# A change to a kernel

A Trainium2 kernel in raw Bass. Each change is traced through the code before it is run; then its result is given, and at the end why.

## The inputs

From the reference program:

~~~python
kernel_name = 'mk_early_fusion_d2_tok_img512_r4_6f2d3e'
~~~

The reference program's inputs, by name, type and shape:

~~~text
x: float32 [32, 1, 128, 128]
txt: float32 [32, 77, 128]
L0_tok_W1_w: float32 [128, 256]
L0_tok_W1_b: float32 [128]
L0_tok_W1_sw: float32 [128, 256]
L0_tok_W1_sb: float32 [128]
L0_tok_W2_w: float32 [128, 256]
L0_tok_W2_b: float32 [128]
L0_tok_W2_sw: float32 [128, 256]
L0_tok_W2_sb: float32 [128]
L0_tok_W3_w: float32 [128, 128]
L0_tok_W3_b: float32 [128]
L0_tok_eps_in1: float32 [256]
L0_tok_eps_out1: float32 [128]
L0_tok_eps_in2: float32 [256]
L0_tok_eps_out2: float32 [128]
L0_attn_w_qkv: float32 [384, 128]
L0_attn_w_proj: float32 [128, 128]
L0_attn_b_proj: float32 [128]
L0_ffn_gfc1_w: float32 [128, 128]
L0_ffn_gfc1_b: float32 [128]
L0_ffn_gfc2_w: float32 [8, 128]
L0_ffn_gfc2_b: float32 [8]
L0_ffn_W1: float32 [512, 128]
L0_ffn_b1: float32 [512]
L0_ffn_W2: float32 [128, 512]
L0_ffn_b2: float32 [128]
L0_ffn_ln_g: float32 [128]
L0_ffn_ln_b: float32 [128]
L0_ffn_tv_W1: float32 [8, 512, 128]
L0_ffn_tv_b1: float32 [8, 512]
L0_ffn_tv_W2: float32 [8, 128, 512]
L0_ffn_tv_b2: float32 [8, 128]
L0_ffn_tv_ln_g: float32 [8, 128]
L0_ffn_tv_ln_b: float32 [8, 128]
L1_attn_Wq: float32 [128, 128]
L1_attn_bq: float32 [128]
L1_attn_Wk: float32 [128, 128]
L1_attn_bk: float32 [128]
L1_attn_Wv: float32 [128, 128]
L1_attn_bv: float32 [128]
L1_attn_Wp: float32 [128, 128]
L1_attn_bp: float32 [128]
L1_ffn_gate_w: float32 [8, 128]
L1_ffn_biases: float32 [8]
L1_ffn_w1: float32 [8, 128, 256]
L1_ffn_w3: float32 [8, 128, 256]
L1_ffn_w2: float32 [8, 256, 128]
L1_ffn_sw1: float32 [128, 256]
L1_ffn_sw3: float32 [128, 256]
L1_ffn_sw2: float32 [256, 128]
~~~

## The kernel

This version passes the check below. Parts that the changes do not touch are left out, as marked.

~~~python
from contextlib import ExitStack
import concourse.bass as bass
from concourse import mybir
P = 128
B, NP_, NT, D = 32, 64, 77, 128
N = NP_ + NT
T = B * N
NTAIL = N - P
CH = 376
NCH = T // CH
SUB = 94
NSUB = CH // SUB
H, HD = 8, 16
KC = 40
HT = H * NTAIL
E = 8
F = 512
HID = 256
FW = F + 5
GB = 2 * N
LN_EPS = 1e-5
LN_MERGE = 0.03
BIG = 3.0e38
ALU = mybir.AluOpType
ACT = mybir.ActivationFunctionType
AX = mybir.AxisListType.X
F32 = mybir.dt.float32
F32R = mybir.dt.float32r
CONST = {}
# ... lines 30 to 35 left out
NCONST = _at
VECS = ["W1_b", "W1_sb", "W2_b", "W2_sb", "eps_out1", "eps_out2", "W3_b", "b_proj", "gfc1_b", "b2",
        "ln_g", "ln_b", "bq", "bk", "bv", "bp", "b1n", "b2n", "eo1", "eo2", "lng", "lnb", "bpn",
        "eps", "tmp0", "tmp1"]
VEC = {n: i for i, n in enumerate(VECS)}
SLOT = {n: i for i, n in enumerate(["W3", "gfc1", "proj", "v0", "Wq", "Wk", "Wv", "Wp",
                                    "n1a", "n1b", "n2a", "n2b", "gfc2", "gate", "tvg", "tvs"])}
UN = 2 * (E + 1)
ORDER = [E] + list(range(E))
PHASES = ["ln1", "attn0", "ln2", "ffn", "lnf", "lna", "attn1", "lnm", "moe"]
NORMS = ["ln1", "ln2", "lnf", "lna", "lnm"]
def is_known(u):
    return isinstance(u, int)
def reuse(eng, sem, u, depth):
    if is_known(u):
        if u >= depth:
            eng.wait_ge(sem, u - depth + 1)
    else:
        eng.wait_ge(sem, u - depth + 1)
def reuse3(eng, sem, u):
    if not is_known(u) or u >= 2:
        eng.wait_ge(sem, u * 3 - 3)
def run_steps(eng, units, lag, body, head):
    total = units + lag
    rounds = (units - head) // 2
    for t in range(head):
        body(t, t % 2)
    with eng.Fori(0, rounds) as i:
        for r in range(2):
            body(i * 2 + (head + r), r)
    for t in range(head + 2 * rounds, total):
        body(t, t % 2)
def live(t, k, units):
    return not is_known(t) or 0 <= t - k < units
def early_fusion(nc, x, txt, tok, attn0, ffn, attn1, moe, const, out, stop=99):
    with ExitStack() as ctx:
        def sb(name, shape, dt=F32, scope=None):
            return (scope or ctx).enter_context(nc.sbuf_tensor(name, shape, dt))
        sems = {}
        def S(name):
            if name not in sems:
                sems[name] = ctx.enter_context(nc.semaphore(name))
            return sems[name]
        ps = [ctx.enter_context(nc.psum_tensor(f"ps{i}", [P, 512], F32)) for i in range(2)]
        ps3a = ctx.enter_context(nc.psum_tensor("ps3a", [P, 3, 512], F32))
        ps3b = ctx.enter_context(nc.psum_tensor("ps3b", [P, 3, 512], F32))
        bank = [ps[0][:, :], ps[1][:, :]] + [ps3a[:, i, :] for i in range(3)] + [ps3b[:, i, :] for i in range(3)]
        hT = sb("hT", [P, T])
        xn = sb("xn", [P, T])
# ... lines 85 to 90 left out
        arena = sb("arena", [P, B * FW + B * F], scope=early)
        def C(name, rows=P):
            a, n = CONST[name]
            return cst[0:rows, a:a + n]
        def V(name, rows=P):
            return vec[0:rows, VEC[name]:VEC[name] + 1]
        def W(name):
            return wT[:, SLOT[name], :]
        used = [0]
        def take(n):
            a = used[0]
            used[0] += n
            assert used[0] <= arena.shape[1], used[0]
            return arena[:, a:a + n]
# ... lines 105 to 107 left out
        xT = take(2 * 2048).rearrange("p (k n) -> p k n", k=2)
# ... lines 109 to 138 left out
        wparts = sb("wparts", [P, 2, 3 * (E + 1) * HID], F32R)
        ln_late = sb("ln_late", [P, 4, CH])
        middle = ctx.enter_context(ExitStack())
        wraw_e = sb("wraw_e", [P, 3 * (E + 1) * HID], scope=middle)
# ... lines 143 to 146 left out
        arena = sb("arena1", [P, 13000], scope=middle)
# ... lines 148 to 186 left out
        m_o = sb("m_o", [P, NSUB, D])
        def expert(part, kind, e, k):
            at = (kind * (E + 1) + e) * HID + k * P
            return wparts[:, part, at:at + P]
        def chunk(buf, c, n=CH):
            return buf[:, bass.ds(c * n, n)]
        def sample(buf, b):
            return buf[:, bass.ds(b * N, N)]
        def meet(eng, phase):
            eng.drain().then_inc(S("phases_met"), 1)
            eng.wait_ge(S("phases_met"), 5 * (PHASES.index(phase) + 1))
        def merged_dst(w, c, s):
            if w == 0:
                return w1m[:, :, 0:F].rearrange("p b (j g) -> p g j b", j=8)[:, bass.ds(c * 8 + 2 * s, 2)]
            v = w2m[:, :, :].rearrange("p b (k j g) -> p g k j b", k=4, j=8)
            return v[:, bass.ds(c * 2 + s // 2, 1), 2 * (s % 2):2 * (s % 2) + 2].rearrange("p a k j b -> p (a k) j b")
        def gate_hidden(t):
            return hbuf[:, t % 4 // 2, 2 * (t % 2):2 * (t % 2) + 2, :]
        def merged_bias(b, k):
            return w1m[:, bass.ds(b, 1), F + k]
# ... lines 207 to 219 left out
        X0, X1, TEXT = range(0, 6), range(6, 12), range(12, 20)
        block = ctx.enter_context(nc.Block())
        @block.sync
        def _(sp):
# ... lines 224 to 245 left out
            for k in range(2):
                sp.dma_start(wqk[:, k, :], attn0["w_qkv"][128 * k:128 * k + 128]).then_inc(S("vec_in"), 16)
            for n, a in {"b_proj": attn0["b_proj"], "gfc1_b": ffn["gfc1_b"], "b2": ffn["b2"], "ln_g": ffn["ln_g"],
                         "ln_b": ffn["ln_b"], "bq": attn1["bq"], "bk": attn1["bk"], "bv": attn1["bv"], "bp": attn1["bp"]}.items():
                sp.dma_start(V(n), a.unsqueeze(1)).then_inc(S("vec_in"), 16)
            sp.dma_start(cst[0:KC, first:], const[0:KC, first:]).then_inc(S("select_in"), 16)
            sp.dma_start(tvb[0:E, 0:F], ffn["tv_b1"]).then_inc(S("tvb_in"), 16)
            sp.dma_start(tvb[0:E, F:F + D], ffn["tv_b2"]).then_inc(S("tvb_in"), 16)
            sp.dma_start(tvb[E:E + 1, 0:F], ffn["b1"].unsqueeze(0)).then_inc(S("tvb_in"), 16)
            sp.dma_start(tvb[E:E + 1, F:F + D], ffn["b2"].unsqueeze(0)).then_inc(S("tvb_in"), 16)
            sp.wait_ge(S("g9_ones"), 1)
            sp.dma_start(g9[0:E, B:B + 1], ffn["gfc2_b"].unsqueeze(1)).then_inc(S("g9_in"), 16)
            for ph in ("ln1", "attn0", "ln2", "ffn"):
                meet(sp, ph)
            for w, (tv, base) in enumerate((("tv_W1", "W1"), ("tv_W2", "W2")) if stop > 4 else ()):
                tvr = ffn[tv].rearrange("e (j g) c -> (e j) (g c)", j=8)
                bsr = ffn[base].rearrange("(j g) c -> j (g c)", j=8)
                def load(n, r):
                    if not (is_known(n) and n == 0):
                        sp.wait_ge(S("mg_mm"), n * 8 + (4 * r - 4))
                    at = (n * 2 + (r - 8 * w)) * 1024
                    sp.dma_start(tvc[0:64, r, :], tvr[:, bass.ds(at, 1024)]).then_inc(S(f"tv_in{r}"), 16)
                    sp.dma_start(tvc[64:72, r, :], bsr[:, bass.ds(at, 1024)]).then_inc(S(f"tv_in{r}"), 16)
                if w == 0:
                    load(0, 0)
                    load(0, 1)
                with sp.Fori(1 if w == 0 else 4, 4 if w == 0 else 8) as n:
                    for r in range(2):
                        load(n, r)
            meet(sp, "lnf")
            for i, (dst, src) in enumerate(((m_w1, "w1"), (m_w3, "w3"))):
                sp.dma_start(dst[:, 0:E, :], moe[src].rearrange("e d h -> d e h")).then_inc(S(f"moe_in{i}"), 16)
                sp.dma_start(dst[:, E, :], moe["s" + src]).then_inc(S(f"moe_in{i}"), 16)
            for k in range(2):
                sp.dma_start(m_w2[:, 0:E, k, :], moe["w2"].rearrange("e (k h) d -> k h e d", k=2)[k]).then_inc(S("moe_in2"), 16)
                sp.dma_start(m_w2[:, E, k, :], moe["sw2"].rearrange("(k h) d -> k h d", k=2)[k]).then_inc(S("moe_in2"), 16)
            meet(sp, "lna")
            for ph in ("attn1", "lnm"):
                meet(sp, ph)
            sp.dma_start(m_bias[0:SUB, :], moe["biases"].unsqueeze(0).to_broadcast([SUB, E])).then_inc(S("bias_in"), 16)
            meet(sp, "moe")
            o = out.rearrange("b n d -> (b n) d").rearrange("(c s p) d -> c p s d", s=NSUB, p=SUB)
            if stop > 8:
                sp.sem_inc(S("stored"), 16)
                with sp.Fori(0, NCH) as c:
                    sp.wait_ge(S("out_copied"), c + 1)
                    sp.dma_start(o[bass.ds(c, 1)].rearrange("a p s d -> (a p) s d"), m_o[0:SUB]).then_inc(S("stored"), 16)
                sp.wait_ge(S("stored"), 16 * (NCH + 1))
            else:
                for n, v in (("tvb_in", 64), ("g9_in", 16), ("moe_in0", 32), ("moe_in1", 32), ("moe_in2", 64), ("bias_in", 16), ("select_in", 16)):
                    sp.wait_ge(S(n), v)
                sp.dma_start(out.rearrange("b n d -> (b n d)").rearrange("(p t) -> p t", p=P), hT[:, :]).then_inc(S("stored"), 16)
                sp.wait_ge(S("stored"), 16)
        def route_pe(pe, t, done):
            if 0 <= t - 1 < NCH:
                pe.wait_ge(S("r_sc"), t)
                if t >= 2:
                    pe.wait_ge(S("r_s"), t - 1)
                for s in range(NSUB):
                    mm = pe.transpose(bank[7][0:SUB, s * E:(s + 1) * E], m_sc[0:E, (t - 1) % 2, s * SUB:(s + 1) * SUB], ident[0:E, 0:E])
                mm.then_inc(S("r_tr"), 1)
            if 0 <= t < NCH:
                pe.wait_ge(S("ln_out"), done + t + 1)
                pe.matmul(bank[6][0:E, 0:CH], W("gate")[:, 0:E], chunk(xn, t), start=True, stop=True).then_inc(S("r_mm"), 1)
        def route_act(act, t):
            if 0 <= t < NCH:
                act.wait_ge(S("r_mm"), t + 1)
                if t >= 2:
                    act.wait_ge(S("r_tr"), t - 1)
                act.copy(m_sc[0:E, t % 2, :], bank[6][0:E, 0:CH]).then_inc(S("r_sc"), 1)
        def route_dve(dve, t):
            if 0 <= t < NCH:
                dve.wait_ge(S("r_tr"), t + 1)
                dve.tensor_copy(m_s[0:SUB, t * NSUB:(t + 1) * NSUB, :], bank[7][0:SUB, 0:NSUB * E].rearrange("p (s e) -> p s e", e=E)).then_inc(S("r_s"), 1)
        def ln_pe(pe, name):
            done = NCH * NORMS.index(name)
            ln_a = ln_early if name in ("ln1", "ln2") else ln_late
            src = xn if name == "lnf" else hT
            def body(t, r):
                if live(t, 0, NCH):
                    if t >= 4:
                        pe.wait_ge(S("ln_out"), t + (done - 3))
                    pe.matmul(bank[r][:, 0:CH], C("centre"), chunk(src, t), start=True, stop=True).then_inc(S("ln_cen"), 1)
                if live(t, 2, NCH):
                    q = (r - 2) % 4
                    pe.wait_ge(S("ln_sq"), t + (done - 1))
                    if t >= 4:
                        pe.wait_ge(S("ln_var_read"), t + (done - 3))
                    pe.matmul(bank[4 + q % 2][:, 0:CH], C("average"), ln_a[:, q, :], start=True, stop=True).then_inc(S("ln_var"), 1)
            for t in range(NCH + 2):
                body(t, t % 4)
                if name == "lnm":
                    route_pe(pe, t - 4, done)
            if name == "lnm":
                for t in range(NCH - 2, NCH + 1):
                    route_pe(pe, t, done)
        def ln_act(act, name):
            done = NCH * NORMS.index(name)
            ln_a = ln_early if name in ("ln1", "ln2") else ln_late
            def body(t, r):
                if live(t, 0, NCH):
                    act.wait_ge(S("ln_cen"), t + (done + 1))
                    if t >= 4:
                        act.wait_ge(S("ln_out"), t + (done - 3))
                    act.activation(ln_a[:, r, :], bank[r][:, 0:CH], ACT.Square).then_inc(S("ln_sq"), 1)
                if live(t, 2, NCH):
                    q = (r - 2) % 4
                    act.wait_ge(S("ln_var"), t + (done - 1))
                    act.activation(ln_a[:, q, :], bank[4 + q % 2][:, 0:CH], ACT.Ln, bias=V("eps")).then_inc(S("ln_var_read"), 1)
                    act.wait_ge(S("ln_var_read"), t + (done - 1))
                    act.activation(ln_a[:, q, :], ln_a[:, q, :], ACT.Exp, scale=-0.5).then_inc(S("ln_rs"), 1)
            for t in range(NCH + 2):
                body(t, t % 4)
                if name == "lnm":
                    route_act(act, t - 4)
            if name == "lnm":
                for t in range(NCH - 2, NCH):
                    route_act(act, t)
        def ln_dve(dve, name):
            done = NCH * NORMS.index(name)
            ln_a = ln_early if name in ("ln1", "ln2") else ln_late
            def body(t, r):
                dve.wait_ge(S("ln_rs"), t + (done + 1))
                dve.tensor_tensor(chunk(xn, t), bank[r][:, 0:CH], ln_a[:, r, :], ALU.mult).then_inc(S("ln_out"), 1)
                if name == "lnf":
                    dve.wait_ge(S("ln_out"), t + (done + 1))
                    dve.tensor_scalar(chunk(xn, t), chunk(xn, t), V("lng"), V("lnb"), ALU.mult, ALU.add).then_inc(S("lnf_aff"), 1)
                    dve.wait_ge(S("lnf_aff"), t + 1)
                    dve.tensor_tensor(chunk(hT, t), chunk(hT, t), chunk(xn, t), ALU.add)
                if name == "lnm":
                    dve.wait_ge(S("ln_out"), t + (done + 1))
                    dve.tensor_copy(chunk(xh, t), chunk(xn, t)).then_inc(S("xh_ready"), 1)
            for t in range(NCH):
                body(t, t % 4)
                if name == "lnm":
                    route_dve(dve, t - 3)
            if name == "lnm":
                for t in range(NCH - 3, NCH):
                    route_dve(dve, t)
        @block.gpsimd
        def _(pool):
            pool.memset(V("eps"), LN_EPS).then_inc(S("eps_set"), 1)
            pool.memset(g9[:, B:B + 1], 1.0).then_inc(S("g9_ones"), 1)
            for c in range(4):
                pool.wait_ge(S("tok_n"), c + 1)
                pool.tensor_tensor(mish[:, c % 2, 4, :], mish[:, c % 2, 0, :], mish[:, c % 2, 2, :], ALU.mult).then_inc(S("tok_p"), 1)
            meet(pool, "ln1")
            pool.memset(tvc[64:P, :, :], 0.0).then_inc(S("tvc_zero"), 1)
            pool.memset(gblk[64:P, :, :], 0.0).then_inc(S("tvc_zero"), 1)
            meet(pool, "attn0")
            def stage0(t, r):
                reuse(pool, S("a_v_done"), t, 2)
                pool.tensor_copy(a_x[:, r, :], sample(xn, t)).then_inc(S("a_x_ready"), 1)
            if stop > 2:
                run_steps(pool, B, 0, stage0, 2)
            for ph in ("ln2", "ffn"):
                meet(pool, ph)
            if stop > 4:
                pool.wait_ge(S("mg_act"), 32)
                pool.wait_ge(S("mg_dve"), 32)
                def stage_w(t, r):
                    reuse(pool, S("f_y"), t, 2)
                    pool.tensor_copy(wst[:, r, F:2 * F], w2m[:, bass.ds(t, 1), :].rearrange("p a f -> p (a f)")).then_inc(S("f_w2"), 1)
                run_steps(pool, B, 0, stage_w, 2)
            meet(pool, "lnf")
            if stop > 6:
                pool.memset(b_v[:, :, :, :], 0.0).then_inc(S("b_v_zero"), 1)
            step = (E + 1) * HID
            for k in range(3):
                kind = slice(k * step, (k + 1) * step)
                pool.wait_ge(S(f"moe_in{k}"), 16 * (2 if k < 2 else 4))
                pool.tensor_copy(wparts[:, 0, kind], wraw_e[:, kind]).then_inc(S("w_high"), 1)
                pool.wait_ge(S("w_high"), k + 1)
                pool.tensor_tensor(wparts[:, 1, kind], wraw_e[:, kind], wparts[:, 0, kind].bitcast(F32), ALU.subtract)
            meet(pool, "lna")
            meet(pool, "attn1")
            def masked_keys(t, r):
                if live(t, 0, B):
                    pool.wait_ge(S("b_k_ready"), t + 1)
                    reuse3(pool, S("b_s_done"), t)
                    pool.tensor_tensor(b_km[:, r], b_k[:, r, :].unsqueeze(1).to_broadcast([P, H, N]),
                                       C("hmask").unsqueeze(2).to_broadcast([P, H, N]), ALU.mult).then_inc(S("b_km_ready"), 1)
                if live(t, 1, B):
                    q = (r - 1) % 2
                    reuse(pool, S("b_v_done"), t - 1, 2)
                    pool.tensor_copy(b_x[:, q, :], sample(xn, t - 1))
                    pool.tensor_copy(b_xt[:, q, :].rearrange("p (h n) -> p h n", h=H),
                                     xn[:, bass.ds((t - 1) * N + P, NTAIL)].unsqueeze(1).to_broadcast([P, H, NTAIL])).then_inc(S("b_x_ready"), 1)
            if stop > 6:
                run_steps(pool, B, 1, masked_keys, 4)
# ... lines 436 to 444 left out
                def low_parts(c):
                    for v in range(UN):
                        s = v % 3
                        pool.wait_ge(S("m_hi"), c * UN + (v + 1))
                        pool.tensor_tensor(m_hl[:, s, :], m_hf[:, s, :], m_hh[:, s, :].bitcast(F32), ALU.subtract).then_inc(S("m_lo"), 1)
# ... lines 450 to 453 left out
        def _(pe):
            pe.wait_ge(S("const_in"), 16)
            pe.wait_ge(S("psum_zero"), 8)
            def turn(units):
                sources = {"x0": ("xq_ready", 1), "x1": ("xq_ready", 2), "noisy": ("noisy", 2), "n0": ("nat_in", 16 * 12),
                           "n1": ("nat_in", 16 * 12), "text": ("txt_in", 16)}
                for u in units:
                    kind, srcs, _, rows = turns[u]
                    name, count = sources[kind]
                    pe.wait_ge(S(name), count)
                    if u >= 3:
                        pe.wait_ge(S("turned_out"), u - 2)
                    for i, (src, rows) in enumerate(srcs):
                        mm = pe.transpose(bank[5 + u % 3][:, i * rows:(i + 1) * rows], src, ident[0:rows, 0:rows])
                    mm.then_inc(S("turned"), 1)
            def gate_value(c):
                cols = slice(512 * c, 512 * c + 512)
                if c >= 2:
                    pe.wait_ge(S("tok_x"), c - 1)
                for j, n in enumerate(("n1", "n2")):
                    for k in range(2):
                        mm = pe.matmul(bank[2 * (c % 2) + j], W(n + "ab"[k]), xT[:, k, cols], start=k == 0, stop=k == 1)
                mm.then_inc(S("tok_g"), 1)
            def project(c):
                pe.wait_ge(S("tok_x"), c + 1)
                if c:
                    pe.wait_ge(S("tok_h"), c)
                pe.matmul(bank[4], W("W3"), tokx[:, c % 2, :], start=True, stop=True).then_inc(S("tok_y"), 1)
            turn(X0)
            pe.wait_ge(S("turned_out"), len(X0))
            gate_value(0)
            gate_value(1)
            turn(X1)
            pe.wait_ge(S("turned_out"), len(X0) + len(X1))
            project(0)
            gate_value(2)
            turn(TEXT[0:4])
            project(1)
            gate_value(3)
            turn(TEXT[4:8])
            project(2)
            pe.wait_ge(S("turned_out"), len(turns))
            pe.wait_ge(S("vec_in"), 16 * 11)
            pe.matmul(bank[5][:, 0:P], wqk[:, 0, :], wqk[:, 1, :], start=True, stop=True)
            pe.matmul(bank[5][:, P:2 * P], wN[:, SLOT["v0"], :], W("proj"), start=True, stop=True)
            pe.wait_ge(S("wp_scaled"), 1)
            pe.matmul(bank[5][:, 2 * P:2 * P + 1], W("Wp"), V("bv"), start=True, stop=True).then_inc(S("wprod"), 1)
            project(3)
            meet(pe, "ln1")
            if stop > 1:
                ln_pe(pe, "ln1")
            meet(pe, "attn0")
            def attn0_step(t, r):
                q = (r - 1) % 2
                if live(t, 0, B):
                    reuse(pe, S("a_u_ready"), t, 1)
                    pe.matmul(bank[0][:, 0:N], pq[:, 0, :], sample(xn, t), start=True, stop=True).then_inc(S("a_u_done"), 1)
                if live(t, 3, B):
                    pe.wait_ge(S("a_a_ready"), t - 2)
# ... lines 513 to 518 left out
                if live(t, 1, B):
# ... lines 520 to 522 left out
                    pe.matmul(sc[:, 0:N], a_u[:, q, 0:P], sample(xn, t - 1), start=True, stop=True)
                    pe.matmul(sc[0:NTAIL, N:2 * N], a_u[:, q, P:N], sample(xn, t - 1), start=True, stop=True, skip_group_check=True).then_inc(S("a_s_done"), 1)
                if live(t, 3, B):
                    pe.wait_ge(S("a_x_ready"), t - 2)
# ... lines 527 to 543 left out
            if stop > 4:
                for t in range(B // 2):
                    reuse(pe, S("gh_done"), t, 4)
                    pe.matmul(bank[t % 4][:, 0:GB], W("gfc1"), chunk(xn, t, GB), start=True, stop=True).then_inc(S("gh_mm"), 1)
                pe.wait_ge(S("gh_sum"), B // 2)
                pe.matmul(bank[4][0:E, 0:B], W("gfc2")[:, 0:E], ghm[:, :], start=True, stop=True).then_inc(S("g_mm"), 1)
# ... lines 550 to 552 left out
                for k in range(5):
                    mm = pe.matmul(bank[6][:, k * B:(k + 1) * B], tvb[:, k * P:(k + 1) * P], g9[:, 0:B], start=True, stop=True, skip_group_check=True)
                mm.then_inc(S("bm_mm"), 1)
                pe.wait_ge(S("gblk_ready"), 1)
                def merge(n, r):
                    pe.wait_ge(S(f"tv_in{r}"), n * 32 + 32)
                    for s in range(4):
                        if not (is_known(n) and n == 0):
                            pe.wait_ge(S("mg_act" if s % 2 == 0 else "mg_dve"), n * 4 + (2 * r + s // 2 - 3))
                        for k in range(2):
                            mm = pe.matmul(bank[4 * r + s][:, k * 256:(k + 1) * 256], tvc[:, r, (2 * s + k) * P:(2 * s + k + 1) * P],
                                           gblk[:, :, :].rearrange("p j b -> p (j b)"), start=True, stop=True, skip_group_check=True)
                        mm.then_inc(S("mg_mm"), 1)
                pe.wait_ge(S("bm_copied"), 1)
                for r in range(2):
# ... lines 568 to 573 left out
                def ffn_step(t, r):
                    if live(t, 0, B):
# ... lines 576 to 578 left out
                        for k in range(4):
                            mm = pe.matmul(bank[2 * r + k // 2][:, (k % 2) * N:(k % 2) * N + N], wst[:, r, k * P:(k + 1) * P],
                                           sample(xn, t), start=True, stop=True, skip_group_check=True)
                        mm.then_inc(S("f_mm"), 1)
                    if live(t, 1, B):
                        q = (r - 1) % 2
# ... lines 585 to 587 left out
                        reuse(pe, S("f_res"), t - 1, 2)
                        for k in range(4):
                            mm = pe.matmul(bank[4 + q][:, 0:N], wst[:, q, F + k * P:F + (k + 1) * P], hbuf[:, q, k, :],
                                           start=k == 0, stop=k == 3)
                        mm.then_inc(S("f_y"), 1)
                run_steps(pe, B, 1, ffn_step, 4)
            meet(pe, "lnf")
            if stop > 5:
                ln_pe(pe, "lnf")
            meet(pe, "lna")
            if stop > 6:
                ln_pe(pe, "lna")
            meet(pe, "attn1")
            def attn1_step(t, r):
                q = (r - 1) % 2
                if live(t, 0, B):
                    reuse(pe, S("b_vm_ready"), t - 2, 1)
                    if is_known(t) and 0 < t < 3:
                        pe.wait_ge(S("b_k_ready"), t)
                    xs = sample(xn, t)
                    pe.matmul(bank[0][:, 0:N], W("Wq"), xs, start=True, stop=True)
                    pe.matmul(bank[0][:, N:2 * N], W("Wk"), xs, start=True, stop=True, skip_group_check=True).then_inc(S("b_qk_done"), 1)
# ... lines 610 to 623 left out
                if live(t, 1, B):
                    pe.wait_ge(S("b_km_ready"), t)
                    pe.wait_ge(S("b_qm_ready"), t)
                    for g in range(3):
# ... lines 628 to 631 left out
                        if g == 2:
                            mm = pe.matmul(ps3a[0:HT, 2, 2 * N:3 * N], b_qm[:, q].rearrange("p h n -> p (h n)"), b_k[:, q, :], start=True, stop=True, skip_group_check=True)
                        mm.then_inc(S("b_s_done"), 1)
                if live(t, 2, B):
                    pe.wait_ge(S("b_x_ready"), t - 1)
                    pe.wait_ge(S("b_k_ready"), min(t + 1, B) if is_known(t) else t + 1)
                    pe.matmul(bank[0][:, 0:P], b_x[:, r, 0:P], W("Wv"), start=True, stop=True)
                    pe.matmul(bank[0][0:HT, P:2 * P], b_xt[:, r, :], W("Wv"),
# ... lines 640 to 654 left out
            if stop > 8:
                pe.wait_ge(S("comb"), 1)
                for c in range(NCH):
                    if c >= 8:
                        pe.wait_ge(S(f"ct{c % 2}"), c // 2 - 3)
                    for s in range(NSUB):
                        mm = pe.transpose(bank[c % 8][0:KC, s * SUB:(s + 1) * SUB], m_c40[0:SUB, c * NSUB + s, :], ident[0:SUB, 0:SUB])
                    mm.then_inc(S("ct_tr"), 1)
            meet(pe, "moe")
            if stop > 8:
                pe.sem_inc(S("m_tr"), 1)
                pe.sem_inc(S("m_y"), 3)
                def turn_out(cb):
                    pe.wait_ge(S("cb_taken"), cb + 1)
                    for s in range(NSUB):
                        mm = pe.transpose(bank[7][0:SUB, s * P:(s + 1) * P], m_f[:, s * SUB:(s + 1) * SUB], ident)
                    mm.then_inc(S("m_tr"), 1)
                def three(dst, e, kind, k, high, low, start, stop_):
                    pe.matmul(dst, expert(0, kind, e, k), high, start=start, stop=False)
                    pe.matmul(dst, expert(0, kind, e, k), low, start=False, stop=False)
                    return pe.matmul(dst, expert(1, kind, e, k), high, start=False, stop=stop_)
                def down(c, v):
                    if v == 0:
                        pe.wait_ge(S("m_f"), c + 1)
                    pe.wait_ge(S("m_lo"), c * UN + (v + 4))
                    three(bank[6][:, 0:CH], ORDER[v // 2], 2, v % 2, m_hh[:, v % 3, :], m_hl[:, v % 3, :], v == 0, v == UN - 1).then_inc(S("m_y"), 1)
                def chunk_pe(c, first=False):
                    for v in range(UN):
# ... lines 683 to 685 left out
                        three(bank[2 * s][:, 0:CH], ORDER[v // 2], 0, v % 2, chunk(xh, c), chunk(xl, c), True, True)
                        three(bank[2 * s + 1][:, 0:CH], ORDER[v // 2], 1, v % 2, chunk(xh, c), chunk(xl, c), True, True).then_inc(S("m_ab"), 1)
                        if v == 6 and not first:
                            pe.wait_ge(S("m_f"), c + 1)
# ... lines 690 to 711 left out
        def _(act):
# ... lines 713 to 723 left out
            act.activation(V("eo2"), V("tmp1"), ACT.Sqrt).then_inc(S("f_sqrt"), 1)
            act.preload_act_table_set("natural_log_exp_and_others")
            def turned(units):
                for u in units:
                    kind, srcs, dst, rows = turns[u]
                    act.wait_ge(S("turned"), u + 1)
                    act.copy(dst, bank[5 + u % 3][:, 0:len(srcs) * rows].rearrange("p (a b) -> p a b", a=len(srcs))).then_inc(S("turned_out"), 1)
            def gate_bias(c):
                act.wait_ge(S("tok_g"), c + 1)
                act.activation(mish[:, c % 2, 0, :], bank[2 * (c % 2)], ACT.Identity, bias=V("b1n")).then_inc(S("tok_gb"), 1)
            def gate_exp(c):
                act.wait_ge(S("tok_m"), c + 1)
                act.activation(mish[:, c % 2, 1, :], mish[:, c % 2, 1, :], ACT.Exp).then_inc(S("tok_e"), 1)
            turned(X0)
            act.wait_ge(S("n_b"), 2)
            gate_bias(0)
            gate_exp(0)
            gate_bias(1)
            turned(X1)
            gate_exp(1)
            gate_bias(2)
            turned(TEXT[0:4])
            gate_exp(2)
            gate_bias(3)
            turned(TEXT[4:8])
            gate_exp(3)
            act.wait_ge(S("wprod"), 1)
            act.copy(pq[:, :, :], bank[5][:, 0:2 * P].rearrange("p (a b) -> p a b", a=2))
            act.activation(V("bpn"), bank[5][:, 2 * P:2 * P + 1], ACT.Identity, bias=V("bp"))
            meet(act, "ln1")
            if stop > 1:
                ln_act(act, "ln1")
            meet(act, "attn0")
            def attn0_step(t, r):
                if live(t, 0, B):
# ... lines 759 to 778 left out
            if stop > 4:
# ... lines 780 to 793 left out
                def ffn_step(t, r):
                    if live(t, 0, B):
                        reuse(act, S("f_mm"), t, 2)
                        act.copy(wst[:, r, 0:F], w1m[:, bass.ds(t, 1), 0:F].rearrange("p a f -> p (a f)")).then_inc(S("f_w1"), 1)
                    if live(t, 1, B):
                        q = (r - 1) % 2
                        act.wait_ge(S("f_mm"), t)
                        reuse(act, S("f_y"), t - 1, 2)
                        act.activation(hbuf[:, q, 0, :], bank[2 * q][:, 0:N], ACT.Relu, bias=merged_bias(t - 1, 0))
                        act.activation(hbuf[:, q, 1, :], bank[2 * q][:, N:2 * N], ACT.Relu, bias=merged_bias(t - 1, 1)).then_inc(S("f_h_act"), 1)
                run_steps(act, B, 1, ffn_step, 4)
            meet(act, "lnf")
            if stop > 5:
                ln_act(act, "lnf")
            meet(act, "lna")
            if stop > 6:
                ln_act(act, "lna")
            meet(act, "attn1")
            def attn1_step(t, r):
                if live(t, 0, B):
                    act.wait_ge(S("b_qk_done"), t + 1)
                    reuse3(act, S("b_s_done"), t)
                    act.activation(b_q[:, r, :], bank[0][:, 0:N], ACT.Identity, bias=V("bq")).then_inc(S("b_q_ready"), 1)
                    reuse(act, S("b_km_ready"), t, 2)
# ... lines 818 to 846 left out
            if stop > 8:
                act.sem_inc(S("cb_taken"), 1)
                def out_act(n):
                    act.wait_ge(S("m_tr"), n + 1)
                    act.wait_ge(S("stored"), n * 16)
                    act.copy(m_o[0:SUB], bank[7][0:SUB].rearrange("p (s d) -> p s d", s=NSUB)).then_inc(S("out_copied"), 1)
                def high_part(c, v):
                    act.wait_ge(S("m_prod"), c * UN + (v + 4))
                    act.wait_ge(S("m_y"), c * UN + (v + 1))
                    act.copy(m_hh[:, v % 3, :], m_hf[:, v % 3, :]).then_inc(S("m_hi"), 1)
# ... lines 857 to 880 left out
        def _(dve):
            for i in range(8):
                dve.memset(bank[i], 0.0).then_inc(S("psum_zero"), 1)
            def gather_pixels(t):
                dve.wait_ge(S(f"x_in{t}"), 16)
                dve.tensor_copy(xq[:, t].rearrange("p w (r c) -> p w r c", c=16), xp[:, t].rearrange("p r w c -> p w r c")).then_inc(S("xq_ready"), 1)
# ... lines 887 to 893 left out
            for k in range(2):
                dve.scalar_tensor_tensor(ea[:, k, :], ei[:, k, :], V(f"eo{k + 1}"), sw[:, k, :], ALU.mult, ALU.mult).then_inc(S("n_sw"), 1)
                dve.tensor_scalar(V(f"b{k + 1}n"), V(f"W{k + 1}_sb"), V(f"eo{k + 1}"), V(f"W{k + 1}_b"), ALU.mult, ALU.add).then_inc(S("n_b"), 1)
            dve.wait_ge(S("n_sw"), 2)
            for k in range(2):
                s0 = SLOT["n1a"] + 2 * k
                dve.tensor_tensor(wN[:, s0:s0 + 2, :], ea[:, k, :].rearrange("p (a c) -> p a c", a=2),
                                  wraw[:, k, :].rearrange("p (a c) -> p a c", a=2), ALU.add).then_inc(S("noisy"), 1)
            gather_pixels(1)
            def clamp(c):
                dve.wait_ge(S("tok_gb"), c + 1)
                dve.tensor_scalar(mish[:, c % 2, 1, :], mish[:, c % 2, 0, :], 30.0, None, ALU.min).then_inc(S("tok_m"), 1)
            def to_stream(c):
                dve.wait_ge(S("tok_y"), c + 1)
                dve.scalar_tensor_tensor(hT[:, 8 * c * N:(8 * c + 8) * N].rearrange("p (b n) -> p b n", n=N)[:, :, 0:NP_],
                                         bank[4].rearrange("p (b n) -> p b n", n=NP_), V("W3_b"),
                                         C("pos").unsqueeze(1).to_broadcast([P, 8, NP_]), ALU.add, ALU.add).then_inc(S("tok_h"), 1)
            dve.wait_ge(S("w3b_in"), 16)
            clamp(0)
            for c in range(4):
                m = mish[:, c % 2]
                dve.wait_ge(S("tok_e"), c + 1)
                dve.scalar_tensor_tensor(m[:, 2, :], m[:, 1, :], 2.0, m[:, 1, :], ALU.add, ALU.mult).then_inc(S("tok_n"), 1)
                dve.wait_ge(S("tok_n"), c + 1)
                dve.tensor_scalar(m[:, 3, :], m[:, 2, :], 2.0, None, ALU.add).then_inc(S("tok_d"), 1)
                dve.wait_ge(S("tok_d"), c + 1)
                dve.reciprocal(m[:, 3, :], m[:, 3, :]).then_inc(S("tok_r"), 1)
                if c < 3:
                    clamp(c + 1)
                if c >= 1:
                    to_stream(c - 1)
                dve.wait_ge(S("tok_p"), c + 1)
                dve.wait_ge(S("tok_r"), c + 1)
                dve.tensor_tensor(m[:, 4, :], m[:, 4, :], m[:, 3, :], ALU.mult).then_inc(S("tok_q"), 1)
                dve.wait_ge(S("tok_q"), c + 1)
                dve.scalar_tensor_tensor(tokx[:, c % 2, :], bank[2 * (c % 2) + 1], V("b2n"), m[:, 4, :], ALU.add, ALU.mult).then_inc(S("tok_x"), 1)
                if c == 1:
                    dve.wait_ge(S("turned_out"), len(X0) + len(X1))
                    dve.tensor_scalar(W("Wp"), W("Wp"), D ** -0.5, None, ALU.mult).then_inc(S("wp_scaled"), 1)
            dve.wait_ge(S("vec_in"), 16 * 11)
            for k, (v, n) in enumerate((("ln_g", "lng"), ("ln_b", "lnb"))):
                dve.tensor_scalar(tvln[:, k, :], W("tvg" if k == 0 else "tvs")[:, 0:E], V(v), None, ALU.subtract).then_inc(S("ln_d"), 1)
                dve.wait_ge(S("ln_d"), 3 * k + 1)
                dve.tensor_reduce(V(n), tvln[:, k, :], AX, ALU.add).then_inc(S("ln_d"), 1)
                dve.wait_ge(S("ln_d"), 3 * k + 2)
                dve.tensor_scalar(V(n), V(n), LN_MERGE, V(v), ALU.mult, ALU.add).then_inc(S("ln_d"), 1)
            to_stream(3)
            meet(dve, "ln1")
# ... lines 942 to 944 left out
            def attn0_step(t, r):
# ... lines 946 to 965 left out
                if live(t, 4, B):
                    dve.wait_ge(S("a_o_done"), t - 3)
                    dve.scalar_tensor_tensor(sample(hT, t - 4), bank[3 + r][:, 0:N], V("b_proj"), sample(hT, t - 4), ALU.add, ALU.add).then_inc(S("a_h"), 1)
            if stop > 2:
                run_steps(dve, B, 4, attn0_step, 6)
# ... lines 971 to 974 left out
            if stop > 4:
                for t in range(B // 2):
                    dve.wait_ge(S("gh_done"), t + 1)
                    dve.tensor_reduce(ghm[:, 2 * t:2 * t + 2], gate_hidden(t), AX, ALU.add).then_inc(S("gh_sum"), 1)
                dve.wait_ge(S("g9_in"), 16)
                dve.wait_ge(S("g_mm"), 1)
                dve.memset(g9[:, 0:B], 1.0).then_inc(S("g9_ready"), 1)
                dve.wait_ge(S("g9_ready"), 1)
                dve.tensor_scalar(g9[0:E, 0:B], bank[4][0:E, 0:B], 1.0 / N, g9[0:E, B:B + 1], ALU.mult, ALU.add).then_inc(S("g9_ready"), 1)
                dve.wait_ge(S("grep_mm"), 1)
                dve.tensor_copy(gcol[:, :], bank[5][0:72, 0:B]).then_inc(S("gcol_ready"), 1)
# ... lines 986 to 999 left out
                def ffn_step(t, r):
                    if live(t, 0, B):
                        dve.wait_ge(S("f_mm"), t + 1)
                        reuse(dve, S("f_y"), t, 2)
                        for k in (2, 3):
                            ins = dve.tensor_scalar(hbuf[:, r, k, :], bank[2 * r + 1][:, (k - 2) * N:(k - 1) * N], merged_bias(t, k), 0.0, ALU.add, ALU.max)
                        ins.then_inc(S("f_h_dve"), 1)
                    if live(t, 1, B):
                        q = (r - 1) % 2
                        dve.wait_ge(S("f_y"), t)
                        dve.scalar_tensor_tensor(sample(xn, t - 1), bank[4 + q][:, 0:N], merged_bias(t - 1, 4), sample(xn, t - 1), ALU.add, ALU.add).then_inc(S("f_res"), 1)
                run_steps(dve, B, 1, ffn_step, 4)
            meet(dve, "lnf")
            if stop > 5:
                ln_dve(dve, "lnf")
            meet(dve, "lna")
            if stop > 6:
                ln_dve(dve, "lna")
            meet(dve, "attn1")
            def attn1_step(t, r):
                q = (r - 1) % 2
                if live(t, 2, B):
                    dve.wait_ge(S("b_e_ready"), t * 3 - 3)
                    dve.reciprocal(b_r[:, r, 0:8], b_s[:, r, 0:8]).then_inc(S("b_r1"), 1)
                    dve.reciprocal(b_r[0:HT, r, 8:9], b_s[0:HT, r, 8:9]).then_inc(S("b_r2"), 1)
# ... lines 1025 to 1032 left out
                if live(t, 4, B):
                    dve.wait_ge(S("b_y_done"), t - 3)
                    dve.scalar_tensor_tensor(sample(hT, t - 4), bank[1][:, 256:256 + N], V("bpn"), sample(hT, t - 4), ALU.add, ALU.add).then_inc(S("b_h"), 1)
                if live(t, 1, B):
                    for g in range(3):
# ... lines 1038 to 1068 left out
            if stop > 8:
# ... lines 1070 to 1072 left out
                def chain(ins):
                    count[0] += 1
                    ins.then_inc(S("router"), 1)
                    dve.wait_ge(S("router"), count[0])
                SB = NCH * NSUB
                s_, b_, one1, one2, tmp = m_s[0:SUB], m_t[0][0:SUB], m_t[1][0:SUB], m_t[2][0:SUB], m_t[3][0:SUB]
                mx = m_1[4][0:SUB, :]
                def wide(v):
                    return v.unsqueeze(2).to_broadcast([SUB, SB, E])
                def narrow(v):
                    return v.unsqueeze(1).to_broadcast([SUB, SB, E])
                def first_best(onehot, val):
                    chain(dve.tensor_reduce(mx, val, AX, ALU.max))
                    chain(dve.tensor_tensor(onehot, val, wide(mx), ALU.is_equal))
                    chain(dve.tensor_tensor(onehot, onehot, narrow(C("rank", SUB)), ALU.mult))
                    chain(dve.tensor_reduce(m_1[3][0:SUB, :], onehot, AX, ALU.max))
                    chain(dve.tensor_tensor(onehot, narrow(C("rank", SUB)), wide(m_1[3][0:SUB, :]), ALU.is_equal))
                def without(dst, val, onehot):
                    chain(dve.scalar_tensor_tensor(dst, onehot, -BIG, val, ALU.mult, ALU.add))
# ... lines 1092 to 1120 left out
            if stop > 8:
# ... lines 1122 to 1124 left out
                def finish(n):
                    dve.wait_ge(S("m_y"), n * UN + 3)
                    dve.wait_ge(S("m_tr"), n)
                    dve.tensor_tensor(m_f[:, :], bank[6][:, 0:CH], hT[:, bass.ds((n - 1) * CH, CH)], ALU.add).then_inc(S("m_f"), 1)
                def chunk_dve(c, first=False):
                    for v in range(UN):
# ... lines 1131 to 1135 left out
                        if e < E:
# ... lines 1137 to 1139 left out
                            dve.tensor_tensor(m_g[:, s, :], src, m_cb[:, e % 2, :], ALU.mult).then_inc(S(used_up), 1)
                            dve.wait_ge(S(used_up), c * E + (e + 1 + (2 if v % 2 == 1 else 0)))
                            src = m_g[:, s, :]
                        dve.wait_ge(S("m_lo"), c * UN + (v + 1))
# ... lines 1144 to 1150 left out
def diagonal(values, r):
    v = values[:, r].rearrange("p h n -> p (h n)")
    return bass.AP(v.tensor, v.offset, [v.ap[0], [P + HD, H], [1, HD]])
_INS = ['x', 'txt', 'L0_tok_W1_w', 'L0_tok_W1_b', 'L0_tok_W1_sw', 'L0_tok_W1_sb', 'L0_tok_W2_w', 'L0_tok_W2_b', 'L0_tok_W2_sw', 'L0_tok_W2_sb', 'L0_tok_W3_w', 'L0_tok_W3_b', 'L0_tok_eps_in1', 'L0_tok_eps_out1', 'L0_tok_eps_in2', 'L0_tok_eps_out2', 'L0_attn_w_qkv', 'L0_attn_w_proj', 'L0_attn_b_proj', 'L0_ffn_gfc1_w', 'L0_ffn_gfc1_b', 'L0_ffn_gfc2_w', 'L0_ffn_gfc2_b', 'L0_ffn_W1', 'L0_ffn_b1', 'L0_ffn_W2', 'L0_ffn_b2', 'L0_ffn_ln_g', 'L0_ffn_ln_b', 'L0_ffn_tv_W1', 'L0_ffn_tv_b1', 'L0_ffn_tv_W2', 'L0_ffn_tv_b2', 'L0_ffn_tv_ln_g', 'L0_ffn_tv_ln_b', 'L1_attn_Wq', 'L1_attn_bq', 'L1_attn_Wk', 'L1_attn_bk', 'L1_attn_Wv', 'L1_attn_bv', 'L1_attn_Wp', 'L1_attn_bp', 'L1_ffn_gate_w', 'L1_ffn_biases', 'L1_ffn_w1', 'L1_ffn_w3', 'L1_ffn_w2', 'L1_ffn_sw1', 'L1_ffn_sw3', 'L1_ffn_sw2']
def shape_constants(np):
    c = np.zeros((P, NCONST), np.float32)
    def put(name, a):
        at, n = CONST[name]
        c[0:a.shape[0], at:at + n] = a
# ... lines 1160 to 1178 left out
def build(nc, args, const, out, stop=99):
    def group(prefix):
        return {n[len(prefix):]: a for n, a in args.items() if n.startswith(prefix)}
    early_fusion(nc, args["x"], args["txt"], group("L0_tok_"), group("L0_attn_"), group("L0_ffn_"),
                 group("L1_attn_"), group("L1_ffn_"), const, out, stop)
def kernel(**inputs):
# ... lines 1185 to 1190 left out
    for name in _INS:
        a = _np.ascontiguousarray(inputs[name])
        arrays[f"in_{name}_dram"] = a
        args[name] = nc.dram_tensor(f"in_{name}_dram", a.shape, _mybir.dt.from_np(a.dtype), kind="ExternalInput").ap()
    arrays["shape_constants"] = shape_constants(_np)
    const = nc.dram_tensor("shape_constants", (P, NCONST), F32, kind="ExternalInput").ap()
    out = nc.dram_tensor("out_0_dram", (B, N, D), F32, kind="ExternalOutput").ap()
# ... lines 1198 to 1201 left out
~~~

## The check

Each version is built for the chip and then run in the instruction-level simulator with its race detector on. The run must end, and the outputs must be finite and agree with the reference within bounds. A version can fail by a data race, a semaphore race, a deadlock, NaN or inf, wrong values, a read of memory that it has not written, or a refusal by the build. The simulator fills memory that was never written with NaN and refuses most reads of bytes that still belong to an earlier tile. The race detector takes semaphore waits and drains, with what follows from them, as order. Queue order serves between TensorE's matmuls and transposes, except in the row-tile case below; on another engine it does not order a compute instruction's write after an earlier compute instruction's read, whatever the distance. It also counts as data races, when nothing orders them, two engines on one PSUM bank and 32-partition quadrant, reads included; two matmuls from different row tiles of one tiling mode into one bank and quadrant; and two Pool instructions in which different Q7 cores both read or both write the same 16 partitions, the cores being counted from each operand's start partition. A wait on an engine's compute instruction covers its earlier compute instructions. Most reads of SBUF or PSUM bytes last written under another tensor's name are refused, padding included.

## Change 1, to the kernel above

~~~diff
--- before.py
+++ after.py
@@ -364,7 +364,15 @@
         def ln_dve(dve, name):
             done = NCH * NORMS.index(name)
             ln_a = ln_early if name in ("ln1", "ln2") else ln_late
+            def high_part(k):
+                kind = slice(k * (E + 1) * HID, (k + 1) * (E + 1) * HID)
+                dve.wait_ge(S(f"moe_in{k}"), 16 * (2 if k < 2 else 4))
+                dve.tensor_copy(wparts[:, 0, kind], wraw_e[:, kind]).then_inc(S("w_high"), 1)
             def body(t, r):
+                if name == "lnf" and t in (5, 8):
+                    high_part(t // 8)
+                if name == "lna" and t == 0:
+                    high_part(2)
                 dve.wait_ge(S("ln_rs"), t + (done + 1))
                 dve.tensor_tensor(chunk(xn, t), bank[r][:, 0:CH], ln_a[:, r, :], ALU.mult).then_inc(S("ln_out"), 1)
                 if name == "lnf":
@@ -412,12 +420,11 @@
                 pool.memset(b_v[:, :, :, :], 0.0).then_inc(S("b_v_zero"), 1)
             step = (E + 1) * HID
             for k in range(3):
+                if k == 2:
+                    meet(pool, "lna")
                 kind = slice(k * step, (k + 1) * step)
-                pool.wait_ge(S(f"moe_in{k}"), 16 * (2 if k < 2 else 4))
-                pool.tensor_copy(wparts[:, 0, kind], wraw_e[:, kind]).then_inc(S("w_high"), 1)
                 pool.wait_ge(S("w_high"), k + 1)
                 pool.tensor_tensor(wparts[:, 1, kind], wraw_e[:, kind], wparts[:, 0, kind].bitcast(F32), ALU.subtract)
-            meet(pool, "lna")
             meet(pool, "attn1")
             def masked_keys(t, r):
                 if live(t, 0, B):
@@ -466,30 +473,39 @@
                     for i, (src, rows) in enumerate(srcs):
                         mm = pe.transpose(bank[5 + u % 3][:, i * rows:(i + 1) * rows], src, ident[0:rows, 0:rows])
                     mm.then_inc(S("turned"), 1)
-            def gate_value(c):
-                cols = slice(512 * c, 512 * c + 512)
+            def product(c, j):
+                for k in range(2):
+                    mm = pe.matmul(bank[2 * (c % 2) + j], W(("n1", "n2")[j] + "ab"[k]), xT[:, k, 512 * c:512 * c + 512], start=k == 0, stop=k == 1)
+                return mm
+            def gate(c):
+                if c >= 2:
+                    pe.wait_ge(S("tok_gb"), c - 1)
+                product(c, 0).then_inc(S("tok_g"), 1)
+            def value(c):
                 if c >= 2:
                     pe.wait_ge(S("tok_x"), c - 1)
-                for j, n in enumerate(("n1", "n2")):
-                    for k in range(2):
-                        mm = pe.matmul(bank[2 * (c % 2) + j], W(n + "ab"[k]), xT[:, k, cols], start=k == 0, stop=k == 1)
-                mm.then_inc(S("tok_g"), 1)
+                product(c, 1).then_inc(S("tok_v"), 1)
             def project(c):
                 pe.wait_ge(S("tok_x"), c + 1)
                 if c:
                     pe.wait_ge(S("tok_h"), c)
                 pe.matmul(bank[4], W("W3"), tokx[:, c % 2, :], start=True, stop=True).then_inc(S("tok_y"), 1)
-            turn(X0)
-            pe.wait_ge(S("turned_out"), len(X0))
-            gate_value(0)
-            gate_value(1)
+            turn(X0[0:5])
+            pe.wait_ge(S("turned_out"), 5)
+            gate(0)
+            turn(X0[5:6])
+            value(0)
+            gate(1)
             turn(X1)
+            value(1)
             pe.wait_ge(S("turned_out"), len(X0) + len(X1))
+            gate(2)
             project(0)
-            gate_value(2)
+            value(2)
+            gate(3)
             turn(TEXT[0:4])
             project(1)
-            gate_value(3)
+            value(3)
             turn(TEXT[4:8])
             project(2)
             pe.wait_ge(S("turned_out"), len(turns))
@@ -742,9 +758,9 @@
             turned(X1)
             gate_exp(1)
             gate_bias(2)
-            turned(TEXT[0:4])
             gate_exp(2)
             gate_bias(3)
+            turned(TEXT[0:4])
             turned(TEXT[4:8])
             gate_exp(3)
             act.wait_ge(S("wprod"), 1)
@@ -926,6 +942,7 @@
                 dve.wait_ge(S("tok_r"), c + 1)
                 dve.tensor_tensor(m[:, 4, :], m[:, 4, :], m[:, 3, :], ALU.mult).then_inc(S("tok_q"), 1)
                 dve.wait_ge(S("tok_q"), c + 1)
+                dve.wait_ge(S("tok_v"), c + 1)
                 dve.scalar_tensor_tensor(tokx[:, c % 2, :], bank[2 * (c % 2) + 1], V("b2n"), m[:, 4, :], ALU.add, ALU.mult).then_inc(S("tok_x"), 1)
                 if c == 1:
                     dve.wait_ge(S("turned_out"), len(X0) + len(X1))
~~~

### Trace

1. The diff, hunk by hunk.
- `ln_dve`: VectorE gains `high_part(k)`, which waits `moe_in{k}`, reads `wraw_e`, writes `wparts[:,0,kind]` and increments `w_high`. It is called in lnf at t=5 and t=8 and in lna at t=0.
- Pool: loses its copies and its `moe_in` waits; `meet(pool,"lna")` moves in front of k=2.
- PE: `gate_value` splits into `gate` (banks 0/2, `tok_g`) and `value` (banks 1/3, new semaphore `tok_v`). `gate(c)` waits `tok_gb` for c>=2 and `value(c)` waits `tok_x`. `X0` is turned as 5+1 units.
- ACT: `turned(TEXT[0:4])` moves after `gate_bias(3)`.
- DVE: adds `wait_ge(S("tok_v"), c + 1)` before the `tokx` write.

2. `high_part` indices. T=32*141=4512 and NCH=4512/376=12, so t=5 and t=8 both occur. `t // 8` gives 0 and 1, and lna at t=0 gives k=2. `w_high` therefore counts 1, 2, 3 on one engine. The thresholds on `moe_in` are 32, 32 and 64: two DMAs each for w1 and w3, and two loops of two for w2. All are issued by sp after `meet(sp, "lnf")` with no further wait, so VectorE is not blocked for ever.

3. Does Pool still see the DMA data in `wraw_e`? Its subtraction waits `w_high >= k+1`, and VectorE makes that increment only after waiting `moe_in{k}`. The order carries through. The same wait orders the `wparts[:,0]` write before Pool's read.

4. Meet counts. Pool does k=0 and k=1, then meets lna, then waits `w_high >= 3`. VectorE reaches `high_part(2)` after its own lna meet, so there is no cycle. The k=2 reads now fall in the lna phase. The printed lna work writes `xn` and `ln_late`, both separate from `wraw_e`; attn1 begins after every engine drains at its meet. VectorE writing F32R is legal in form.

5. PE first trips. `turn(X0[0:5])`, then `turned_out >= 5`, then `gate(0)`. `value(0)` and `gate(1)` follow `turn(X0[5:6])` with no wait for `turned_out` 6. Do they read what unit 5 delivers? The `turns` table is in left-out lines. The sizes fit eight pixel units and four weight groups of four slots, which would let unit 5 be a group not needed until `project(0)`, and that comes after `turned_out >= 12`. The printed lines do not settle this, so no verdict rests on it.

6. PSUM reuse. `gate(2)` writes bank 0 after `tok_gb >= 1`, which is ACT's read of bank 0. `gate(3)` writes bank 2 after `tok_gb >= 2`. `value(2)` writes bank 1 after `tok_x >= 1`, VectorE's read, and `value(3)` writes bank 3 after `tok_x >= 2`. Each reader of the old contents is covered. `tok_v` counts 1..4 in order 0,1,2,3 and matches `c + 1` on VectorE, so the value product is complete before its read.

7. Deadlock over the front part. ACT's `gate_bias(3)` needs `tok_g` 4, from `gate(3)`. PE before it needs `turned_out` 12, `tok_x` 1 and `tok_gb` 2. `tok_x` 1 needs `tok_e` 1, `tok_gb` 2, `tok_p` 1 and `tok_v` 1, all produced earlier. `gate_exp(2)` needs `tok_m` 3, meaning `clamp(2)`, after `tok_gb` 3. The text turn u=15 needs `turned_out` 13, delivered once ACT passes `gate_bias(3)`. `project(1)` needs `tok_x` 2 and `tok_h` 1; `to_stream(0)`'s own wait is `tok_y` 1. No cycle appears.

8. The removed wait also guarded an SBUF buffer. `gate_bias(c)` writes `mish[:, c % 2, 0, :]`, so c=2 overwrites the slot used by c=0. Readers of that slot for c=0 are `clamp(0)` on VectorE and, on Pool, `pool.tensor_tensor(mish[:, c % 2, 4, :], mish[:, c % 2, 0, :], mish[:, c % 2, 2, :], ALU.mult)`, which increments `tok_p` to 1.

Before the change, `gate_bias(2)` waited `tok_g >= 3`. That came from `gate_value(2)`, which waited `tok_x >= 1`. VectorE made `tok_x` 1 after `dve.wait_ge(S("tok_p"), c + 1)` with c=0. Pool's read was thereby ordered before ACT's write.

9. Does another path now order Pool's c=0 read before `gate_bias(2)`? On PE, everything before `gate(2)`'s increment is: `turned_out` up to 12, the turn source waits, and `tok_gb >= 1`. `value(1)` has no wait since c<2, and `project(0)` with `tok_x >= 1` now comes after `gate(2)`. None of these carries `tok_p`.

On ACT, before `gate_bias(2)` comes `gate_exp(1)`, waiting `tok_m >= 2`. VectorE makes that in `clamp(1)` during c=0, after `tok_r` is issued but before `dve.wait_ge(S("tok_p"), c + 1)`. So `tok_m` 2 covers `clamp(0)`'s read, yet not Pool's. ACT itself never waits `tok_p`. The read of `mish[:,0,0,:]` by Pool and its overwrite by ACT are unordered.

10. The same for c=3 against c=1. `gate(3)` now has behind it only `tok_x >= 1` and `tok_gb >= 2`; Pool's c=1 read signals `tok_p` 2. ACT's `gate_exp(2)` waits `tok_m` 3, from `clamp(2)`, placed before VectorE's wait on `tok_p` 2. This pair on `mish[:,1,0,:]` is unordered as well.

11. Other `mish` slots. `gate_exp(2)` rewrites slot 1 after `clamp(2)`, which follows VectorE's c=0 work and its `tok_n` wait; that is ordered. Pool's c=2 write of slot 4 follows `tok_n` 3, made after `tok_x` 1 was issued. VectorE's c=1 wait on `tok_q` 2 lies between and covers the earlier read on that engine. That one closes.

12. Weighing. The Trainium skill's architecture page says engines run in parallel and synchronise only through semaphores, so plausible timing does not serve as order. The step 9 pair lacks order on every schedule, early in the kernel and before any numeric comparison. The `turned_out` question of step 5, if it were a fault, would also be a missing order. The forecast is a data race on `mish[:, 0, 0, :]` between Pool's product and ACT's `gate_bias(2)`.

Verdict before the run: it fails with a data race (chance of passing: 6 in 100).

### Result

The version failed with a data race.

~~~text
RaceCondition: Single-core race (core 0)
WRITE(arena) without proper synchronization with prior op READ(arena) which is Pool instruction #8, but this WRITE is only synchronized with Pool instructions through #4.
Prior Instruction I-212 :  PL TensorTensor wait:S[tok_n]>=1 out=[dt.float32@arena_set+22784:[[32928, 128], [1, 512]]] in=[dt.float32@arena_set+20736:[[32928, 128], [1, 512]], dt.float32@arena_set+21760:[[32928, 128], [1, 512]]] op=AluOpType.mult  update:S[tok_p]++1
Current Instruction I-3132 : ACT Activation wait:S[tok_g]>=3 out=[dt.float32@arena_set+20736:[[32928, 128], [1, 512]]] in=[dt.float32@ps0_set:[[512, 128], [1, 512]], dt.float32@vec_set+16:[[26, 128], [1, 1]], 1, 0] func=ActivationFunctionType.Identity  update:S[tok_gb]++1
~~~

## Trying a fix

Steps 8 to 10 found this. I-212 is Pool's c=0 product, the prior read (Pool #8); I-3132, with `S[tok_g]>=3`, is `gate_bias(2)`, ordered only through Pool #4. One guard on ACT, waiting `tok_p >= c - 1`, covers c=2 and c=3 and leaves PE's early gates alone.

~~~diff
--- before.py
+++ after.py
@@ -747,4 +747,6 @@
             def gate_bias(c):
                 act.wait_ge(S("tok_g"), c + 1)
+                if c >= 2:
+                    act.wait_ge(S("tok_p"), c - 1)
                 act.activation(mish[:, c % 2, 0, :], bank[2 * (c % 2)], ACT.Identity, bias=V("b1n")).then_inc(S("tok_gb"), 1)
             def gate_exp(c):
~~~

`gate_bias(2)` now follows `tok_p` 1 and `gate_bias(3)` follows `tok_p` 2, so both overwrites come after Pool's reads. Those products need only `tok_n` 1 and 2, hence `gate_exp(0)` and `gate_exp(1)`, which ACT issues earlier, so no cycle forms. The main remaining risk is unit 5 of `turns`: if it carries an operand of `value(0)` or `gate(1)`, another fault shows. Sizes make a later-needed weight group likely. Chance of passing: 86 in 100.

The patched version passed the check.

The pass confirms that the `tok_p` waits order both overwrites and close no cycle; it was not run on a chip. This cures the fault and gives up the overlap of these gate writes with Pool's earlier products. The forecast's "need only `tok_n` 1 and 2, hence" `gate_exp` omits `tok_v` 1 from `value(0)`, which VectorE awaits before `tok_n` 2. It also guessed at the left-out `turns`.

## Why change 1 failed

Before the change, `gate_value(2)` waited `tok_x >= 1` before it incremented `tok_g` to 3. VectorE issues the `tok_x` instruction after `dve.wait_ge(S("tok_p"), c + 1)`, so that chain carried Pool's read to ACT.

The rule that decides the case is in the Trainium skill's architecture overview: engines synchronize only through semaphores, and unsynced access to one memory is a real hazard. A chip could thus overwrite the gate input before Pool has read it.

The trace in hindsight. Steps 8 and 9 decided it. Step 10 is false in "only `tok_x >= 1` and `tok_gb >= 2`": PE has also waited `turned_out >= 12` before `gate(3)`, as step 7 says. That count carries no `tok_p`, so its second pair, Pool's c=1 read against `gate_bias(3)`, still stands by the code. The run stopped at the first pair, and the new wait for `tok_p >= 2` orders the second in the patched version. Step 9's list of "everything" on PE leaves out the opening waits on `const_in` and `psum_zero`, which carry no `tok_p` either. Step 2's "two loops of two" for w2 is one loop of two passes with two DMAs each; its 64 is right. Step 5 left open what unit 5 of `turns` delivers. The patched version keeps that part of the change, and its pass shows no race there, though the table itself stays unprinted. The order in steps 6, 7 and 11 rests on the printed code, and the pass agrees with it.

To carry over. When a wait is moved or weakened so that work can start earlier, list every buffer that this work and its consumers overwrite, and check that each earlier access to it, on a third engine too, is still ordered before that overwrite.
